# Finer-grained yields in `weigh`, and layer 3 building the next head's edge weights during the current head's last matmul group

A Trainium2 kernel in Tile, reviewed for correctness before it was run.

## The reference

~~~python
import numpy as np
import jax
import jax.numpy as jnp
def _softmax(x, axis=-1):
    return jax.nn.softmax(x, axis=axis)
def _gelu(x):
    return jax.nn.gelu(x, approximate=True)
def _silu(x):
    return jax.nn.silu(x)
def _sigmoid(x):
    return jax.nn.sigmoid(x)
def _layernorm(x, axis=-1, eps=1e-5):
    m = jnp.mean(x, axis=axis, keepdims=True)
    v = jnp.var(x, axis=axis, keepdims=True)
    return (x - m) / jnp.sqrt(v + eps)
def _scatter_add(tgt, idx, src, axis=0):
    return tgt.at[idx].add(src)
def _segment_sum(src, seg, n):
    return jax.ops.segment_sum(src, seg, n)
kernel_name = 'mk_adj_preln_d4_adj_256_c664c3'
def setup_inputs(seed: int = 0):
    np.random.seed(seed)
    _w = jnp.asarray
    def _rec_inputs():
        import jax
        import jax.numpy as jnp
        _gk = jax.random.key(seed)
        x = -0.0002928 + 1 * jax.random.normal(jax.random.fold_in(_gk, 1), (16, 1024, 256), jnp.float32)
        _a = jax.random.bernoulli(jax.random.fold_in(_gk, 2), 0.00390625, (16, 1024, 1024))
        _a = jnp.logical_or(_a, jnp.swapaxes(_a, -1, -2))
        _a = jnp.logical_or(_a, jnp.eye(1024, dtype=bool))
        adj = _a.astype(jnp.int32)
        return x, adj
    x, adj = _rec_inputs()
    def _L0_gnn_setup():
        import jax, jax.numpy as jnp
        import numpy as np
        NEG_INF = -1000000000.0
        SLOPE = 0.2
        key = jax.random.key(seed)
        k1, k2, k3, k4 = jax.random.split(key, 4)
        B, N, Fin, Fout = (16, 1024, 256, 256)
        h = jax.random.normal(k1, (B, N, Fin), dtype=jnp.float32)
        adj = jax.random.randint(k2, (B, N, N), 0, 2, dtype=jnp.int32)
        W = jax.random.normal(k3, (Fin, Fout), dtype=jnp.float32) * (1.0 / np.sqrt(Fin))
        a = jax.random.normal(k4, (2 * Fout,), dtype=jnp.float32) * (1.0 / np.sqrt(2 * Fout))
        return {'h': h, 'adj': adj, 'W': W, 'a': a}
    _L0_gnn_all = _L0_gnn_setup()
    _L0_gnn_in = {k: v for k, v in _L0_gnn_all.items() if k in ('W', 'a', )}
    del _L0_gnn_all
    def _L1_gnn_setup():
        import jax, jax.numpy as jnp
        import numpy as np
        ALPHA = 0.2
        key = jax.random.key(seed)
        k1, k2, k3, k4 = jax.random.split(key, 4)
        B, N, F_IN, F_OUT = (4, 4096, 256, 256)
        h = jax.random.normal(k1, (B, N, F_IN), dtype=jnp.float32)
        adj = jax.random.randint(k2, (B, N, N), 0, 2, dtype=jnp.int32)
        std_W = 1.414 * np.sqrt(2.0 / (F_IN + F_OUT))
        W = jax.random.normal(k3, (F_IN, F_OUT), dtype=jnp.float32) * std_W
        std_a = 1.414 * np.sqrt(2.0 / (1 + 2 * F_OUT))
        a = jax.random.normal(k4, (1, 2 * F_OUT), dtype=jnp.float32) * std_a
        return {'h': h, 'adj': adj, 'W': W, 'a': a}
    _L1_gnn_all = _L1_gnn_setup()
    _L1_gnn_in = {k: v for k, v in _L1_gnn_all.items() if k in ('W', 'a', )}
    del _L1_gnn_all
    def _L2_gnn_setup():
        import jax, jax.numpy as jnp
        import numpy as np
        B, N, F = (4, 2048, 256)
        NEG = -9000000000000000.0
        key = jax.random.key(seed)
        k1, k2, k3, k4 = jax.random.split(key, 4)
        x = jax.random.normal(k1, (B, N, F), dtype=jnp.float32)
        adj = jax.random.randint(k2, (B, N, N), 0, 2, dtype=jnp.int32)
        W = jax.random.normal(k3, (F, F), dtype=jnp.float32) * 0.07
        a = jax.random.normal(k4, (2 * F, 1), dtype=jnp.float32) * 0.07
        return {'x': x, 'adj': adj, 'W': W, 'a': a}
    _L2_gnn_all = _L2_gnn_setup()
    _L2_gnn_in = {k: v for k, v in _L2_gnn_all.items() if k in ('W', 'a', )}
    del _L2_gnn_all
    def _L3_gnn_setup():
        import jax, jax.numpy as jnp
        import numpy as np
        B, N, D = (8, 1024, 256)
        H, HO = (4, 64)
        T = 5
        NEG = -1000000000.0
        EPS = 1e-06
        key = jax.random.key(seed)
        ks = jax.random.split(key, 6)
        nodes_embed = jax.random.normal(ks[0], (B, N, D), dtype=jnp.float32)
        node_adj = jax.random.randint(ks[1], (B, N, N), 0, T + 1)
        W = jax.random.normal(ks[2], (H, D, HO), dtype=jnp.float32) * (1.0 / np.sqrt(D))
        a_src = jax.random.normal(ks[3], (H, T, HO), dtype=jnp.float32) * 0.1
        a_dst = jax.random.normal(ks[4], (H, T, HO), dtype=jnp.float32) * 0.1
        bias = jnp.zeros((H, HO), dtype=jnp.float32)
        ln_gamma = jnp.ones((H, HO), dtype=jnp.float32)
        ln_beta = jnp.zeros((H, HO), dtype=jnp.float32)
        return {'nodes_embed': nodes_embed, 'node_adj': node_adj, 'W': W, 'a_src': a_src, 'a_dst': a_dst, 'bias': bias, 'ln_gamma': ln_gamma, 'ln_beta': ln_beta}
    _L3_gnn_all = _L3_gnn_setup()
    _L3_gnn_in = {k: v for k, v in _L3_gnn_all.items() if k in ('W', 'a_src', 'a_dst', 'bias', 'ln_gamma', 'ln_beta', )}
    del _L3_gnn_all
    return {
        "x": x,
        "adj": adj,
        "L0_gnn_W": _L0_gnn_in["W"],
        "L0_gnn_a": _L0_gnn_in["a"],
        "L1_gnn_W": _L1_gnn_in["W"],
        "L1_gnn_a": _L1_gnn_in["a"],
        "L2_gnn_W": _L2_gnn_in["W"],
        "L2_gnn_a": _L2_gnn_in["a"],
        "L3_gnn_W": _L3_gnn_in["W"],
        "L3_gnn_a_src": _L3_gnn_in["a_src"],
        "L3_gnn_a_dst": _L3_gnn_in["a_dst"],
        "L3_gnn_bias": _L3_gnn_in["bias"],
        "L3_gnn_ln_gamma": _L3_gnn_in["ln_gamma"],
        "L3_gnn_ln_beta": _L3_gnn_in["ln_beta"],
    }
def reference(x, adj, L0_gnn_W, L0_gnn_a, L1_gnn_W, L1_gnn_a, L2_gnn_W, L2_gnn_a, L3_gnn_W, L3_gnn_a_src, L3_gnn_a_dst, L3_gnn_bias, L3_gnn_ln_gamma, L3_gnn_ln_beta):
    import jax
    import jax.numpy as jnp
    def _L0_gnn_ref(h, adj, W, a):
        import jax, jax.numpy as jnp
        import numpy as np
        NEG_INF = -1000000000.0
        SLOPE = 0.2
        Fout = W.shape[1]
        Wh = jnp.einsum('bnf,fo->bno', h, W)
        a1, a2 = (a[:Fout], a[Fout:])
        f1 = Wh @ a1
        f2 = Wh @ a2
        e = jax.nn.leaky_relu(f1[:, :, None] + f2[:, None, :], negative_slope=SLOPE)
        e = jnp.where(adj == 0, NEG_INF, e)
        attention = jax.nn.softmax(e, axis=-1)
        h_prime = jnp.einsum('bij,bjo->bio', attention, Wh)
        return h_prime
    def _L1_gnn_ref(h, adj, W, a):
        import jax, jax.numpy as jnp
        import numpy as np
        ALPHA = 0.2
        F_out = W.shape[1]
        Hh = jnp.einsum('bni,io->bno', h, W)
        a_src = a[0, :F_out]
        a_dst = a[0, F_out:]
        s = jnp.einsum('bno,o->bn', Hh, a_src)
        d = jnp.einsum('bno,o->bn', Hh, a_dst)
        logits = s[:, :, None] + d[:, None, :]
        e = jnp.where(adj != 0, jnp.exp(-jax.nn.leaky_relu(logits, negative_slope=ALPHA)), jnp.zeros((), dtype=Hh.dtype))
        rowsum = jnp.sum(e, axis=-1, keepdims=True)
        rowsum = jnp.where(rowsum == 0.0, 1.0, rowsum)
        h_prime = jnp.einsum('bnm,bmo->bno', e, Hh) / rowsum
        return jax.nn.elu(h_prime)
    def _L2_gnn_ref(x, adj, W, a):
        import jax, jax.numpy as jnp
        import numpy as np
        B, N, F = (4, 2048, 256)
        NEG = -9000000000000000.0
        h = jnp.einsum('bnf,fg->bng', x, W)
        f_src = h @ a[:F, 0]
        f_dst = h @ a[F:, 0]
        e = jax.nn.relu(f_src[:, :, None] + f_dst[:, None, :])
        att = jnp.where(adj > 0, e, NEG)
        att = jax.nn.softmax(att, axis=2)
        h_prime = jnp.einsum('bnm,bmf->bnf', att, h)
        return jax.nn.elu(h_prime)
    def _L3_gnn_ref(nodes_embed, node_adj, W, a_src, a_dst, bias, ln_gamma, ln_beta):
        import jax, jax.numpy as jnp
        import numpy as np
        B, N, D = (8, 1024, 256)
        H, HO = (4, 64)
        T = 5
        NEG = -1000000000.0
        EPS = 1e-06
        h = jnp.einsum('bnd,hde->bhne', nodes_embed, W)
        e_src = jnp.einsum('bhne,hte->bhtn', h, a_src)
        e_dst = jnp.einsum('bhne,hte->bhtn', h, a_dst)
        n_types = a_src.shape[1]
        weight = jnp.zeros(h.shape[:2] + (h.shape[2], h.shape[2]), dtype=h.dtype)
        for t in range(n_types):
            mask = (node_adj == t + 1).astype(h.dtype)[:, None]
            weight = weight + mask * (e_src[:, :, t, :, None] + e_dst[:, :, t, None, :])
        weight = jax.nn.leaky_relu(weight, negative_slope=0.01)
        weight = jnp.where(node_adj[:, None] == 0, NEG, weight)
        attention = jax.nn.softmax(weight, axis=-1)
        dst = jnp.einsum('bhij,bhje->bhie', attention, h) + bias[None, :, None, :]
        out = jax.nn.relu(dst) + h
        mu = out.mean(axis=-1, keepdims=True)
        var = out.var(axis=-1, keepdims=True)
        out = (out - mu) / jnp.sqrt(var + EPS) * ln_gamma[None, :, None, :] + ln_beta[None, :, None, :]
        b, hh, n, e = out.shape
        return out.transpose(0, 2, 1, 3).reshape(b, n, hh * e)
    h = jnp.maximum(_layernorm(x, axis=-1), 0.0)
    x = x + _L0_gnn_ref(h, adj, L0_gnn_W, L0_gnn_a)
    h = jnp.maximum(_layernorm(x, axis=-1), 0.0)
    x = x + _L1_gnn_ref(h, adj, L1_gnn_W, L1_gnn_a)
    h = jnp.maximum(_layernorm(x, axis=-1), 0.0)
    x = x + _L2_gnn_ref(h, adj, L2_gnn_W, L2_gnn_a)
    h = jnp.maximum(_layernorm(x, axis=-1), 0.0)
    x = x + _L3_gnn_ref(h, adj, L3_gnn_W, L3_gnn_a_src, L3_gnn_a_dst, L3_gnn_bias, L3_gnn_ln_gamma, L3_gnn_ln_beta)
    return x
~~~

## The kernel before

This version passed the check below.

~~~python
from contextlib import ExitStack
import concourse.bass as bass
import concourse.tile as tile
from concourse import mybir
from concourse._compat import with_exitstack
from concourse.bass import ts
from concourse.masks import make_identity
F32 = mybir.dt.float32
BF = mybir.dt.bfloat16
U8 = mybir.dt.uint8
I16 = mybir.dt.int16
I32 = mybir.dt.int32
AF = mybir.ActivationFunctionType
ALU = mybir.AluOpType
AX = mybir.AxisListType
P = 128
BIG = 1e30
FMAX = 3e38
TINY = 1e-35
LN_EPS = 1e-5
L3_EPS = 1e-6
SLOPE = 0.2
L3_SLOPE = 0.01
REACH = 75.0
def on_all_partitions(ap: bass.AP, n: int) -> bass.AP:
    return bass.AP(tensor=ap.tensor, offset=ap.offset, ap=[[0, P], [1, n]])
@with_exitstack
def short_path(ctx: ExitStack, tc: tile.TileContext, ins: dict, out: bass.AP, bad: bass.AP):
    nc = tc.nc
    x, adj = ins["x"], ins["adj"]
    B, N, D = x.shape
    H, T, E = ins["L3_a_src"].shape
    NI = N // P
    NK = D // P
    HALF = 512
    NH = N // HALF
    NG = HALF // P
    EXT = [3, 3, 3, 3 * H]
    AHEAD = 2
    LAG = 120.0
    const = ctx.enter_context(tc.tile_pool(name="const", bufs=1))
    nodes = ctx.enter_context(tc.tile_pool(name="nodes", bufs=3))
    adjs = ctx.enter_context(tc.tile_pool(name="adjs", bufs=3))
    wide = ctx.enter_context(tc.tile_pool(name="wide", bufs=3))
    psum = ctx.enter_context(tc.tile_pool(name="psum", bufs=2, space=bass.MemoryType.PSUM))
    ident = const.tile([P, P], F32, name="ident")
    make_identity(nc, ident)
    ident_b = const.tile([P, P], BF, name="ident_b")
    nc.vector.tensor_copy(ident_b, ident)
    minus_half = const.tile([P, 1], F32, name="minus_half")
    nc.vector.memset(minus_half, -0.5)
    ones = const.tile([P, P], F32, name="ones")
    nc.vector.memset(ones, 1.0)
    squares = const.tile([P, B, NI], F32, name="squares")
    inverses = const.tile([P, B, NI], F32, name="inverses")
    xs, masks = {}, {}
    def load(b: int):
        xs[b] = nodes.tile([P, NI, D], F32, name="x_b")
        nc.sync.dma_start(xs[b], x[b].rearrange("(i p) f -> p i f", p=P))
        masks[b] = nodes.tile([P, NI, N], U8, name="mask")
        fetched = {}
        def fetch(i: int):
            fetched[i] = adjs.tile([P, N], BF, name="adj_i")
            nc.gpsimd.dma_start(fetched[i], adj[b, ts(i, P), :])
        for i in range(AHEAD):
            fetch(i)
        yield
        for i in range(NI):
            if i + AHEAD < NI:
                fetch(i + AHEAD)
            adj_i = fetched.pop(i)
            every = wide.tile([P, N], BF, name="wide")
            nc.scalar.activation(
                every, adj_i, AF.Square, bias=minus_half, accum_out=squares[:, b, i : i + 1]
            )
            turned = psum.tile([P, NI, P], BF, name="misc")
            for j in range(NI):
                nc.tensor.transpose(turned[:, j, :], adj_i[:, ts(j, P)], ident_b)
            nc.scalar.copy(masks[b][:, :, ts(i, P)], turned)
            yield
    W = [const.tile([P, NK, D + e], F32, name=f"W{l}") for l, e in enumerate(EXT)]
    for l in range(3):
        nc.sync.dma_start(W[l][:, :, :D], ins[f"L{l}_W"].rearrange("(k p) o -> p k o", p=P))
    for k in range(NK):
        nc.sync.dma_start(
            W[3][:, k, :D].rearrange("p (h e) -> p h e", h=H),
            ins["L3_W"][:, ts(k, P), :].rearrange("h p e -> p h e"),
        )
    bias = const.tile([P, D], F32, name="bias")
    gamma = const.tile([P, D], F32, name="gamma")
    beta = const.tile([P, D], F32, name="beta")
    for t, a in ((bias, ins["L3_bias"]), (gamma, ins["L3_gamma"]), (beta, ins["L3_beta"])):
        nc.sync.dma_start(t, on_all_partitions(a, D))
    for _ in load(0):
        pass
    nc.vector.tensor_scalar_add(beta, beta, -2.0)
    wa = const.tile([P, NK, 3 + H, 2], F32, name="wa")
    with tc.tile_pool(name="prep", bufs=2) as prep:
        for l in range(3):
            a_b = prep.tile([P, 2, D], F32, name="a_b")
            nc.sync.dma_start(
                a_b.rearrange("p s o -> p (s o)"), on_all_partitions(ins[f"L{l}_a"], 2 * D)
            )
            for k in range(NK):
                for s in range(2):
                    prod = prep.tile([P, D], F32, name="prod")
                    nc.vector.tensor_tensor_reduce(
                        prod, W[l][:, k, :D], a_b[:, s, :], op0=ALU.mult, op1=ALU.add,
                        scale=1.0, scalar=0.0, accum_out=wa[:, k, l, s : s + 1],
                    )
        for s, name in enumerate(("L3_a_src", "L3_a_dst")):
            a_b3 = prep.tile([P, H, T, E], F32, name="a_b3")
            nc.sync.dma_start(
                a_b3.rearrange("p h t e -> p (h t e)"), on_all_partitions(ins[name], H * T * E)
            )
            for k in range(NK):
                prod3 = prep.tile([P, H, E], F32, name="prod3")
                nc.vector.tensor_mul(
                    prod3, W[3][:, k, :D].rearrange("p (h e) -> p h e", h=H), a_b3[:, :, 0, :]
                )
                nc.vector.tensor_reduce(wa[:, k, 3:, s], prod3, AX.X, ALU.add)
        forms = [
            (SLOPE, 1 - SLOPE, SLOPE - 1),
            (-SLOPE, SLOPE - 1, 1 - SLOPE),
            (0.0, 1.0, -1.0),
            (L3_SLOPE, 1 - L3_SLOPE, L3_SLOPE - 1),
        ]
        for l, form in enumerate(forms):
            n = EXT[l] // 3
            for c, factor in enumerate(form):
                nc.vector.tensor_scalar_mul(
                    W[l][:, :, D + c * n : D + (c + 1) * n],
                    wa[:, :, l : l + n, 0 if c == 2 else 1],
                    factor,
                )
        wa2 = prep.tile([P, NK, 3 + H, 2], F32, name="wa2")
        nc.vector.tensor_mul(wa2, wa, wa)
        norms = psum.tile([P, 3 + H, 2], F32, name="misc")
        for k in range(NK):
            nc.tensor.matmul(
                norms.rearrange("p g s -> p (g s)"), ones,
                wa2[:, k].rearrange("p g s -> p (g s)"), start=(k == 0), stop=(k == NK - 1),
            )
        both = prep.tile([P, 3 + H], F32, name="both")
        nc.vector.tensor_reduce(both, norms, AX.X, ALU.add)
        worst = prep.tile([P, 1], F32, name="worst")
        nc.vector.tensor_reduce(worst, both, AX.X, ALU.max)
        nc.vector.tensor_scalar(bad, worst, REACH * REACH / (2.0 * D), None, op0=ALU.is_gt)
    edges = ctx.enter_context(tc.tile_pool(name="edges", bufs=NI))
    single = ctx.enter_context(tc.tile_pool(name="single", bufs=1))
    work = ctx.enter_context(tc.tile_pool(name="work", bufs=3))
    small = ctx.enter_context(tc.tile_pool(name="small", bufs=6))
    def inverse_root(var: bass.AP, n: int, eps: float, scale: float = 1.0) -> bass.AP:
        r = small.tile([P, n], F32, name=f"rstd{n}")
        nc.vector.tensor_scalar(r, var, scale, eps, op0=ALU.mult, op1=ALU.add)
        nc.gpsimd.tensor_tensor(r, r, minus_half.to_broadcast([P, n]), op=ALU.pow)
        return r
    def project(l: int, xb: bass.AP, pair: int, evict):
        mv = small.tile([P, 2, nc.vector.BN_AGGR_DIM], F32, name="mv")
        for n in range(2):
            stats = small.tile([P, nc.vector.BN_STATS_DIM], F32, name="stats")
            nc.vector.bn_stats(stats, xb[:, 2 * pair + n, :])
            nc.vector.bn_aggr(mv[:, n, :], stats)
        rstd = inverse_root(mv[:, :, 1], 2, LN_EPS)
        turned = psum.tile([P, NK, 2 * P], F32, name="misc")
        for n in range(2):
            above = work.tile([P, D], F32, name="above")
            nc.vector.tensor_scalar(
                above, xb[:, 2 * pair + n, :], mv[:, n, 0:1], 0.0, op0=ALU.subtract, op1=ALU.max
            )
            for k in range(NK):
                nc.tensor.transpose(turned[:, k, ts(n, P)], above[:, ts(k, P)], ident)
        hT = wide.tile([P, NK, 2 * P], F32, name="hT")
        nc.scalar.copy(hT, turned)
        for n in range(2):
            projected = psum.tile([P, HALF], F32, name="acc", bufs=4)[:, : D + EXT[l]]
            for k in range(NK):
                nc.tensor.matmul(
                    projected, hT[:, k, ts(n, P)], W[l][:, k, :],
                    start=(k == 0), stop=(k == NK - 1),
                )
            evict(2 * pair + n, projected, rstd[:, n : n + 1])
    def weigh(b: int, column, c, op, into: list):
        r = psum.tile([P, N], F32, name="row", bufs=1)
        for i in range(NI):
            nc.tensor.transpose(r[:, ts(i, P)], column(i).to_broadcast([P, P]), ident)
        for j in range(NI):
            w = edges.tile([P, N], F32, name=f"weights{b % 2}")
            nc.vector.scalar_tensor_tensor(
                w, r, c(j), masks[b][:, j, :], op0=op, op1=ALU.mult
            )
            into.append(w)
            if j % 2 == 1:
                yield 1.5
    def inverse(inv: bass.AP, total: bass.AP):
        nc.vector.tensor_scalar_max(inv, total, TINY)
        nc.vector.reciprocal(inv, inv)
    def add_elu(xi: bass.AP, acc: bass.AP):
        inv = small.tile([P, 1], F32, name="inv")
        inverse(inv, acc[:, D : D + 1])
        below = work.tile([P, D], F32, name="below")
        nc.scalar.activation(below, acc[:, :D], AF.Exp, scale=inv)
        above = work.tile([P, D], F32, name="above")
        nc.vector.tensor_scalar(above, acc[:, :D], inv, 0.0, op0=ALU.mult, op1=ALU.max)
        nc.vector.scalar_tensor_tensor(above, below, 1.0, above, op0=ALU.min, op1=ALU.add)
        nc.gpsimd.tensor_add(xi, xi, above)
    def batch(b: int):
        xb = xs.pop(b)
        coming = load(b + 2) if b + 2 < B else iter(())
        def begin(l: int):
            V = nodes.tile([P, NI, H, E + 1], F32, name="V").rearrange("p i h e -> p i (h e)")
            def evict(i: int, projected: bass.AP, rstd: bass.AP):
                nc.scalar.activation(V[:, i, D : D + 3], projected[:, D:], AF.Exp, scale=rstd)
                if l == 2:
                    nc.scalar.mul(V[:, i, :D], projected[:, :D], rstd)
                else:
                    nc.vector.tensor_scalar(
                        V[:, i, :D], projected[:, :D], rstd, V[:, i, D : D + 1],
                        op0=ALU.mult, op1=ALU.mult,
                    )
            return V, evict
        last = {}
        def begin3():
            h3 = last["h3"] = single.tile([P, NI, D], F32, name="h3")
            V3 = nodes.tile([P, NI, H, E + 1], F32, name="V")
            ex = last["ex"] = small.tile([P, NI, 3 * H], F32, name="ex", bufs=2)
            def evict3(i: int, projected: bass.AP, rstd: bass.AP):
                nc.scalar.activation(ex[:, i, :], projected[:, D:], AF.Exp, scale=rstd)
                nc.scalar.mul(h3[:, i, :], projected[:, :D], rstd)
                q = ex[:, i, :H].unsqueeze(2)
                nc.gpsimd.tensor_mul(
                    V3[:, i, :, :E], h3[:, i, :].rearrange("p (h e) -> p h e", h=H),
                    q.to_broadcast([P, H, E]),
                )
                nc.gpsimd.tensor_copy(V3[:, i, :, E:], q)
                nc.gpsimd.tensor_add(xb[:, i, :], xb[:, i, :], beta)
            return V3, evict3
        def attend(l: int, V: bass.AP, finish, then: int):
            weights = []
            yield from weigh(
                b, lambda i: V[:, i, D + 2 : D + 3], lambda j: V[:, j, D + 1 : D + 2],
                ALU.min if l == 1 else ALU.max, weights,
            )
            following = begin(then) if then < 3 else begin3()
            for i in range(NI):
                acc = psum.tile([P, HALF], F32, name="acc", bufs=4)[:, : D + 1]
                for j in range(NI):
                    nc.tensor.matmul(
                        acc, weights[j][:, ts(i, P)], V[:, j, : D + 1],
                        start=(j == 0), stop=(j == NI - 1),
                    )
                finish(i, acc)
                yield 3.6
                if i % 2 == 0 and i > 0:
                    project(then, xb, i // 2 - 1, following[1])
                    yield 4.0
            project(then, xb, NI // 2 - 1, following[1])
            yield 4.0
            return following[0]
        def finish0(i: int, acc: bass.AP):
            inv = inverses[:, b, i : i + 1]
            inverse(inv, acc[:, D : D + 1])
            nc.vector.scalar_tensor_tensor(
                xb[:, i, :], acc[:, :D], inv, xb[:, i, :], op0=ALU.mult, op1=ALU.add
            )
        def finish(i: int, acc: bass.AP):
            add_elu(xb[:, i, :], acc)
        V, evict = begin(0)
        for pair in range(NI // 2):
            project(0, xb, pair, evict)
            yield 4.0
        V = yield from attend(0, V, finish0, 1)
        V = yield from attend(1, V, finish, 2)
        V3 = yield from attend(2, V, finish, 3)
        h3, ex = last["h3"], last["ex"]
        y = single.tile([P, NI, H, E], F32, name="y")
        weights = []
        for n in range(H * NH):
            h, g = divmod(n, NH)
            if g == 0:
                yield from weigh(
                    b, lambda i: ex[:, i, 2 * H + h : 2 * H + h + 1],
                    lambda j: ex[:, j, H + h : H + h + 1], ALU.max, weights,
                )
            accT = psum.tile([P, HALF], F32, name="acc", bufs=4)[: E + 1, :]
            for j in range(NI):
                nc.tensor.matmul(
                    accT, V3[:, j, h, :], weights[h * NI + j][:, ts(g, HALF)],
                    start=(j == 0), stop=(j == NI - 1),
                )
            sums = wide.tile([E + 1, HALF], F32, name="sums")
            nc.scalar.copy(sums, accT)
            next(coming, None)
            yield 7.5
            acc = psum.tile([P, NG, E + 1], F32, name="misc")
            for i in range(NG):
                nc.tensor.transpose(acc[:, i, :], sums[:, ts(i, P)], ident[: E + 1, : E + 1])
            inv = small.tile([P, NG], F32, name="inv4")
            inverse(inv, acc[:, :, E])
            nc.vector.tensor_mul(
                y[:, ts(g, NG), h, :], acc[:, :, :E], inv.unsqueeze(2).to_broadcast([P, NG, E])
            )
            yield 0.5
        for _ in coming:
            pass
        for g in range(NI // 2):
            yg = y[:, ts(g, 2)].rearrange("p i h e -> p i (h e)")
            nc.gpsimd.tensor_add(yg, yg, bias.unsqueeze(1).to_broadcast([P, 2, D]))
            nc.vector.scalar_tensor_tensor(
                yg, yg, 0.0, h3[:, ts(g, 2), :], op0=ALU.max, op1=ALU.add
            )
            heads = y[:, ts(g, 2)].rearrange("p i h e -> p (i h) e")
            shape = [P, 2 * H, E]
            mean = small.tile([P, 2 * H], F32, name="mean")
            nc.vector.tensor_reduce(mean, heads, AX.X, ALU.add)
            nc.vector.tensor_scalar_mul(mean, mean, 1.0 / E)
            nc.vector.tensor_sub(heads, heads, mean.unsqueeze(2).to_broadcast(shape))
            square = wide.tile(shape, F32, name="wide")
            nc.scalar.activation(square, heads, AF.Square)
            var = small.tile([P, 2 * H], F32, name="var")
            nc.vector.tensor_reduce(var, square, AX.X, ALU.add)
            rstd = inverse_root(var, 2 * H, L3_EPS, 1.0 / E)
            nc.vector.tensor_mul(heads, heads, rstd.unsqueeze(2).to_broadcast(shape))
            nc.gpsimd.tensor_mul(yg, yg, gamma.unsqueeze(1).to_broadcast([P, 2, D]))
            nc.gpsimd.tensor_add(yg, yg, xb[:, ts(g, 2), :])
            nc.sync.dma_start(
                out[b, 2 * g * P : 2 * (g + 1) * P, :].rearrange("(i p) f -> p i f", p=P), yg
            )
            yield 2.0
    def stream(first: int):
        if first:
            for _ in load(first):
                yield 2.0
        for b in range(first, B, 2):
            yield from batch(b)
    streams = [[0.0, stream(0)], [LAG, stream(1)]]
    while streams:
        ahead = min(streams, key=lambda s: s[0])
        t = next(ahead[1], None)
        if t is None:
            streams.remove(ahead)
        else:
            ahead[0] += t
    worst = small.tile([P, 1], F32, name="worst_squares")
    nc.vector.tensor_reduce(worst, squares, AX.XY, ALU.max)
    nc.vector.tensor_scalar(worst, worst, N / 4.0 + 1.0, None, op0=ALU.is_gt)
    nc.vector.tensor_max(bad, bad, worst)
    worst = small.tile([P, 1], F32, name="worst_inverses")
    nc.vector.tensor_reduce(worst, inverses, AX.XY, ALU.max)
    nc.vector.tensor_scalar(worst, worst, 0.5 / TINY, None, op0=ALU.is_gt)
    nc.vector.tensor_max(bad, bad, worst)
@with_exitstack
def general_path(ctx: ExitStack, tc: tile.TileContext, ins: dict, out: bass.AP):
    nc = tc.nc
    x, adj = ins["x"], ins["adj"]
    B, N, D = x.shape
    H, T, E = ins["L3_a_src"].shape
    NI = N // P
    NK = D // P
    HALF = 512
    NH = N // HALF
    S = D
    COLS = [D + 1, D + 2, D + 1, D + H * T]
    const = ctx.enter_context(tc.tile_pool(name="g_const", bufs=1))
    nodes = ctx.enter_context(tc.tile_pool(name="g_nodes", bufs=1))
    ident = const.tile([P, P], F32, name="g_ident")
    make_identity(nc, ident)
    minus_half = const.tile([P, 1], F32, name="g_minus_half")
    nc.vector.memset(minus_half, -0.5)
    W = [const.tile([P, NK, c], F32, name=f"g_W{l}") for l, c in enumerate(COLS)]
    Wd = [const.tile([P, NK, 1 if l < 3 else H * T], F32, name=f"g_Wd{l}") for l in range(4)]
    for l in range(3):
        nc.sync.dma_start(W[l][:, :, :D], ins[f"L{l}_W"].rearrange("(k p) o -> p k o", p=P))
    for k in range(NK):
        nc.sync.dma_start(
            W[3][:, k, :D].rearrange("p (h e) -> p h e", h=H),
            ins["L3_W"][:, ts(k, P), :].rearrange("h p e -> p h e"),
        )
    bias = const.tile([P, D], F32, name="g_bias")
    gamma = const.tile([P, D], F32, name="g_gamma")
    beta = const.tile([P, D], F32, name="g_beta")
    for t, a in ((bias, ins["L3_bias"]), (gamma, ins["L3_gamma"]), (beta, ins["L3_beta"])):
        nc.sync.dma_start(t, on_all_partitions(a, D))
    with tc.tile_pool(name="g_prep", bufs=2) as prep:
        forms = [((SLOPE - 1.0,), -1.0), ((1.0 - SLOPE, -SLOPE), 1.0), ((1.0,), -1.0)]
        for l in range(3):
            a_b = prep.tile([P, 2, D], F32, name="g_a_b")
            nc.sync.dma_start(
                a_b.rearrange("p s o -> p (s o)"), on_all_partitions(ins[f"L{l}_a"], 2 * D)
            )
            for k in range(NK):
                wa = prep.tile([P, 2], F32, name="g_wa")
                for s in range(2):
                    prod = prep.tile([P, D], F32, name="g_prod")
                    nc.vector.tensor_tensor_reduce(
                        prod, W[l][:, k, :D], a_b[:, s, :], op0=ALU.mult, op1=ALU.add,
                        scale=1.0, scalar=0.0, accum_out=wa[:, s : s + 1],
                    )
                for n, factor in enumerate(forms[l][0]):
                    nc.vector.tensor_scalar_mul(W[l][:, k, S + n : S + n + 1], wa[:, 0:1], factor)
                nc.vector.tensor_scalar_mul(Wd[l][:, k, :], wa[:, 1:2], forms[l][1])
        for s, name in enumerate(("L3_a_src", "L3_a_dst")):
            a_b3 = prep.tile([P, H, T, E], F32, name="g_a_b3")
            nc.sync.dma_start(
                a_b3.rearrange("p h t e -> p (h t e)"), on_all_partitions(ins[name], H * T * E)
            )
            for k in range(NK):
                wa3 = prep.tile([P, H, T], F32, name="g_wa3")
                for t in range(T):
                    prod3 = prep.tile([P, H, E], F32, name="g_prod3")
                    nc.vector.tensor_mul(
                        prod3, W[3][:, k, :D].rearrange("p (h e) -> p h e", h=H), a_b3[:, :, t, :]
                    )
                    nc.vector.tensor_reduce(wa3[:, :, t], prod3, AX.X, ALU.add)
                nc.vector.tensor_scalar_mul(
                    W[3][:, k, S:] if s == 0 else Wd[3][:, k, :],
                    wa3.rearrange("p h t -> p (h t)"), -1.0,
                )
    work = ctx.enter_context(tc.tile_pool(name="g_work", bufs=1))
    small = ctx.enter_context(tc.tile_pool(name="g_small", bufs=2))
    psum = ctx.enter_context(tc.tile_pool(name="g_psum", bufs=1, space=bass.MemoryType.PSUM))
    def inverse_root(var: bass.AP, n: int, eps: float) -> bass.AP:
        r = small.tile([P, n], F32, name=f"g_rstd{n}")
        nc.vector.tensor_scalar_add(r, var, eps)
        nc.gpsimd.tensor_tensor(r, r, minus_half.to_broadcast([P, n]), op=ALU.pow)
        return r
    def project(l: int, xb: bass.AP):
        hT = nodes.tile([P, NK, N], F32, name="g_hT")
        Wh = nodes.tile([P, NI, COLS[3]], F32, name="g_Wh")
        for i in range(NI):
            stats = small.tile([P, nc.vector.BN_STATS_DIM], F32, name="g_stats")
            mv = small.tile([P, nc.vector.BN_AGGR_DIM], F32, name="g_mv")
            nc.vector.bn_stats(stats, xb[:, i, :])
            nc.vector.bn_aggr(mv, stats)
            rstd = inverse_root(mv[:, 1:2], 1, LN_EPS)
            xn = work.tile([P, D], F32, name="g_xn")
            nc.vector.tensor_scalar(
                xn, xb[:, i, :], mv[:, 0:1], rstd, op0=ALU.subtract, op1=ALU.mult
            )
            turned = psum.tile([P, NK, P], F32, name="g_misc")
            for k in range(NK):
                nc.tensor.transpose(turned[:, k, :], xn[:, ts(k, P)], ident)
            nc.vector.tensor_scalar_max(hT[:, :, ts(i, P)], turned, 0.0)
            projected = psum.tile([P, COLS[l]], F32, name="g_misc")
            for k in range(NK):
                nc.tensor.matmul(
                    projected, hT[:, k, ts(i, P)], W[l][:, k, :], start=(k == 0), stop=(k == NK - 1)
                )
            nc.scalar.copy(Wh[:, i, : COLS[l]], projected)
        return hT, Wh
    def row(l: int, c: int, hT: bass.AP) -> bass.AP:
        p = psum.tile([P, N], F32, name="g_wide")
        for h in range(NH):
            for k in range(NK):
                nc.tensor.matmul(
                    p[:, ts(h, HALF)],
                    Wd[l][:, k, c : c + 1].to_broadcast([P, P]),
                    hT[:, k, ts(h, HALF)],
                    start=(k == 0),
                    stop=(k == NK - 1),
                )
        return p
    def row_pair(l: int, hT: bass.AP, slope: float | None) -> bass.AP:
        r = work.tile([P, T, N], F32, name="g_rows")
        p = row(l, 0, hT)
        nc.scalar.copy(r[:, 0, :], p)
        if slope is not None:
            nc.vector.tensor_scalar_mul(r[:, 1, :], p, slope)
        return r
    def leaky(r: bass.AP, s: bass.AP, op) -> bass.AP:
        f = work.tile([P, N], F32, name="g_f")
        nc.vector.scalar_tensor_tensor(f, r[:, 0, :], s, r[:, 1, :], op0=ALU.add, op1=op)
        return f
    def attend(f: bass.AP, non_edges: bass.AP, values, width: int, shift: bass.AP | None = None):
        masked = work.tile([P, N], F32, name="g_masked")
        least = small.tile([P, 1], F32, name="g_least")
        nc.vector.tensor_tensor_reduce(
            masked, f, non_edges, op0=ALU.add, op1=ALU.min, scale=1.0, scalar=FMAX, accum_out=least
        )
        weights = work.tile([P, N], F32, name="g_weights")
        total = small.tile([P, 1], F32, name="g_total")
        nc.scalar.activation(
            weights, masked, AF.Exp, bias=least if shift is None else shift, scale=-1.0,
            accum_out=total,
        )
        turned = psum.tile([P, N], F32, name="g_wide")
        for j in range(NI):
            nc.tensor.transpose(turned[:, ts(j, P)], weights[:, ts(j, P)], ident)
        weightsT = work.tile([P, N], F32, name="g_weightsT")
        nc.scalar.copy(weightsT, turned)
        acc = psum.tile([P, width], F32, name="g_acc")
        for j in range(NI):
            nc.tensor.matmul(
                acc, weightsT[:, ts(j, P)], values(j), start=(j == 0), stop=(j == NI - 1)
            )
        return acc, total
    def inverse(total: bass.AP) -> bass.AP:
        r = small.tile([P, 1], F32, name="g_inverse")
        nc.vector.reciprocal(r, total)
        return r
    def add_elu(xi: bass.AP, acc: bass.AP, inv: bass.AP):
        below = work.tile([P, D], F32, name="g_below")
        nc.vector.tensor_scalar(below, acc, inv, 0.0, op0=ALU.mult, op1=ALU.min)
        above = work.tile([P, D], F32, name="g_above")
        nc.vector.tensor_scalar(above, acc, inv, 0.0, op0=ALU.mult, op1=ALU.max)
        nc.scalar.activation(below, below, AF.Exp)
        nc.vector.scalar_tensor_tensor(above, below, -1.0, above, op0=ALU.add, op1=ALU.add)
        nc.gpsimd.tensor_add(xi, xi, above)
    def add_normed_heads(i: int, xb: bass.AP, y: bass.AP, Wh: bass.AP):
        yi = y[:, i, :]
        nc.vector.scalar_tensor_tensor(yi, yi, 0.0, Wh[:, i, :D], op0=ALU.max, op1=ALU.add)
        stats = small.tile([P, H, nc.vector.BN_STATS_DIM], F32, name="g_stats_h")
        mv = small.tile([P, H, nc.vector.BN_AGGR_DIM], F32, name="g_mv_h")
        for h in range(H):
            nc.vector.bn_stats(stats[:, h, :], yi[:, ts(h, E)])
            nc.vector.bn_aggr(mv[:, h, :], stats[:, h, :])
        rstd = inverse_root(mv[:, :, 1], H, L3_EPS)
        for h in range(H):
            yh, xh = yi[:, ts(h, E)], xb[:, i, ts(h, E)]
            nc.vector.scalar_tensor_tensor(
                yh, yh, mv[:, h, 0:1], gamma[:, ts(h, E)], op0=ALU.subtract, op1=ALU.mult
            )
            nc.vector.scalar_tensor_tensor(
                xh, yh, rstd[:, h : h + 1], xh, op0=ALU.mult, op1=ALU.add
            )
    def batch(b):
        xb = nodes.tile([P, NI, D], F32, name="g_x")
        nc.sync.dma_start(xb, x[bass.ds(b, 1)].rearrange("o (i p) f -> p (o i) f", p=P))
        adjb = nodes.tile([P, NI, N], BF, name="g_adj")
        no_edge = nodes.tile([P, NI, N], BF, name="g_no_edge")
        for i in range(NI):
            nc.gpsimd.dma_start(
                adjb[:, i, :], adj[bass.ds(b, 1), ts(i, P), :].rearrange("o p j -> (o p) j")
            )
            nc.vector.tensor_scalar(
                no_edge[:, i, :], adjb[:, i, :], 0.0, BIG, op0=ALU.is_equal, op1=ALU.mult
            )
        hT, Wh = project(0, xb)
        r = row_pair(0, hT, SLOPE)
        for i in range(NI):
            f = leaky(r, Wh[:, i, S : S + 1], ALU.min)
            acc, total = attend(f, no_edge[:, i, :], lambda j: Wh[:, j, :D], D)
            nc.vector.scalar_tensor_tensor(
                xb[:, i, :], acc, inverse(total), xb[:, i, :], op0=ALU.mult, op1=ALU.add
            )
        hT, Wh = project(1, xb)
        r = row_pair(1, hT, SLOPE)
        for i in range(NI):
            f = leaky(r, Wh[:, i, S : S + 1], ALU.max)
            acc, total = attend(
                f, no_edge[:, i, :], lambda j: Wh[:, j, :D], D, shift=Wh[:, i, S + 1 : S + 2]
            )
            nc.vector.scalar_tensor_tensor(
                total, total, 0.0, total, op0=ALU.is_equal, op1=ALU.add
            )
            add_elu(xb[:, i, :], acc, inverse(total))
        hT, Wh = project(2, xb)
        r = row_pair(2, hT, None)
        for i in range(NI):
            f = work.tile([P, N], F32, name="g_f")
            nc.vector.tensor_scalar(f, r[:, 0, :], Wh[:, i, S : S + 1], None, op0=ALU.min)
            not_above = work.tile([P, N], BF, name="g_mask")
            nc.vector.tensor_scalar(
                not_above, adjb[:, i, :], 0.0, BIG, op0=ALU.is_le, op1=ALU.mult
            )
            acc, total = attend(f, not_above, lambda j: Wh[:, j, :D], D)
            add_elu(xb[:, i, :], acc, inverse(total))
        hT, Wh = project(3, xb)
        for i in range(NI):
            nc.gpsimd.tensor_add(xb[:, i, :], xb[:, i, :], beta)
        y = nodes.tile([P, NI, D], F32, name="g_y")
        for h in range(H):
            r = work.tile([P, T, N], F32, name="g_rows")
            for t in range(T):
                nc.scalar.copy(r[:, t, :], row(3, h * T + t, hT))
            for i in range(NI):
                s = Wh[:, i, S + h * T : S + (h + 1) * T]
                score = work.tile([P, N], F32, name="g_score")
                first = work.tile([P, N], BF, name="g_mask")
                nc.vector.tensor_scalar(first, adjb[:, i, :], 1.0, None, op0=ALU.is_equal)
                nc.vector.scalar_tensor_tensor(
                    score, r[:, 0, :], s[:, 0:1], first, op0=ALU.add, op1=ALU.mult
                )
                for t in range(1, T):
                    of_type = work.tile([P, N], I16, name="g_of_type")
                    nc.vector.tensor_scalar(
                        of_type, adjb[:, i, :], t + 1.0, None, op0=ALU.is_equal
                    )
                    z = psum.tile([P, N], F32, name="g_wide")
                    nc.scalar.activation(z, r[:, t, :], AF.Identity, bias=s[:, t : t + 1])
                    nc.vector.copy_predicated(score, of_type, z)
                f = work.tile([P, N], F32, name="g_f")
                nc.vector.scalar_tensor_tensor(
                    f, score, L3_SLOPE, score, op0=ALU.mult, op1=ALU.min
                )
                acc, total = attend(f, no_edge[:, i, :], lambda j: Wh[:, j, ts(h, E)], E)
                nc.vector.scalar_tensor_tensor(
                    y[:, i, ts(h, E)], acc, inverse(total), bias[:, ts(h, E)],
                    op0=ALU.mult, op1=ALU.add,
                )
        for i in range(NI):
            add_normed_heads(i, xb, y, Wh)
        nc.sync.dma_start(out[bass.ds(b, 1)].rearrange("o (i p) f -> p (o i) f", p=P), xb)
    with tc.For_i(0, B, 1) as b:
        batch(b)
@with_exitstack
def tile_gat4(
    ctx: ExitStack,
    tc: tile.TileContext,
    x: bass.AP,
    adj: bass.AP,
    L0_W: bass.AP,
    L0_a: bass.AP,
    L1_W: bass.AP,
    L1_a: bass.AP,
    L2_W: bass.AP,
    L2_a: bass.AP,
    L3_W: bass.AP,
    L3_a_src: bass.AP,
    L3_a_dst: bass.AP,
    L3_bias: bass.AP,
    L3_gamma: bass.AP,
    L3_beta: bass.AP,
    out: bass.AP,
):
    nc = tc.nc
    ins = dict(
        x=x, adj=adj, L0_W=L0_W, L0_a=L0_a, L1_W=L1_W, L1_a=L1_a, L2_W=L2_W, L2_a=L2_a,
        L3_W=L3_W, L3_a_src=L3_a_src, L3_a_dst=L3_a_dst, L3_bias=L3_bias, L3_gamma=L3_gamma,
        L3_beta=L3_beta,
    )
    flags = ctx.enter_context(tc.tile_pool(name="flags", bufs=1))
    bad = flags.tile([P, 1], F32, name="bad")
    ones = flags.tile([P, 1], F32, name="ones_1")
    nc.vector.memset(ones, 1.0)
    n_bad = flags.tile([1, 1], I32, name="n_bad")
    short_path(tc, ins, out, bad)
    with tc.tile_pool(name="flag_psum", bufs=1, space=bass.MemoryType.PSUM) as psum:
        bads = psum.tile([1, 1], F32, name="bads")
        nc.tensor.matmul(bads, bad, ones, start=True, stop=True)
        nc.vector.tensor_copy(n_bad, bads)
    with tc.If(nc.values_load(n_bad[0:1, 0:1]) > 0):
        general_path(tc, ins, out)
_INS = [
    "x", "adj", "L0_gnn_W", "L0_gnn_a", "L1_gnn_W", "L1_gnn_a", "L2_gnn_W", "L2_gnn_a", "L3_gnn_W",
    "L3_gnn_a_src", "L3_gnn_a_dst", "L3_gnn_bias", "L3_gnn_ln_gamma", "L3_gnn_ln_beta",
]
def kernel(**inputs):
    import numpy as _np
    import concourse.bacc as _bacc
    import concourse.tile as _tile
    from concourse import mybir as _mybir
    from concourse.bass_utils import run_bass_kernel_spmd as _run
    nc = _bacc.Bacc("TRN2", target_bir_lowering=False, num_devices=1)
    arrays, args = {}, []
    for name in _INS:
        a = _np.ascontiguousarray(inputs[name])
        arrays[f"in_{name}_dram"] = a
        args.append(
            nc.dram_tensor(
                f"in_{name}_dram", a.shape, _mybir.dt.from_np(a.dtype), kind="ExternalInput"
            ).ap()
        )
    args.append(
        nc.dram_tensor(
            "out_0_dram", inputs["x"].shape, _mybir.dt.float32, kind="ExternalOutput"
        ).ap()
    )
    with _tile.TileContext(nc) as tc:
        tile_gat4(tc, *args)
    r = _run(nc, [arrays], core_ids=[0])
    return r.results[0]["out_0_dram"]
~~~

## The change

The change hides the layer-3 weight computation behind matmuls. While the last half of head `h` is accumulated, the row broadcast and the eight weight tiles of head `h + 1` are produced one by one, each taking over the `edges` slot that the matmul just before it has released. `weigh` now yields after its transposes and after every tile, so the two batch streams mix more finely. Layer 3 yields twice within each matmul group instead of once after it.

~~~diff
--- before.py
+++ after.py
@@ -183,16 +183,16 @@
     def weigh(b: int, column, c, op, into: list):
         r = psum.tile([P, N], F32, name="row", bufs=1)
         for i in range(NI):
             nc.tensor.transpose(r[:, ts(i, P)], column(i).to_broadcast([P, P]), ident)
+        yield 0.5
         for j in range(NI):
             w = edges.tile([P, N], F32, name=f"weights{b % 2}")
             nc.vector.scalar_tensor_tensor(
                 w, r, c(j), masks[b][:, j, :], op0=op, op1=ALU.mult
             )
             into.append(w)
-            if j % 2 == 1:
-                yield 1.5
+            yield 0.75
     def inverse(inv: bass.AP, total: bass.AP):
         nc.vector.tensor_scalar_max(inv, total, TINY)
         nc.vector.reciprocal(inv, inv)
     def add_elu(xi: bass.AP, acc: bass.AP):
@@ -274,25 +274,34 @@
         V3 = yield from attend(2, V, finish, 3)
         h3, ex = last["h3"], last["ex"]
         y = single.tile([P, NI, H, E], F32, name="y")
         weights = []
+        def weigh3(h: int):
+            if h == H:
+                return iter(())
+            return weigh(
+                b, lambda i: ex[:, i, 2 * H + h : 2 * H + h + 1],
+                lambda j: ex[:, j, H + h : H + h + 1], ALU.max, weights,
+            )
+        yield from weigh3(0)
         for n in range(H * NH):
             h, g = divmod(n, NH)
-            if g == 0:
-                yield from weigh(
-                    b, lambda i: ex[:, i, 2 * H + h : 2 * H + h + 1],
-                    lambda j: ex[:, j, H + h : H + h + 1], ALU.max, weights,
-                )
+            behind = weigh3(h + 1) if g == NH - 1 else iter(())
+            next(behind, None)
             accT = psum.tile([P, HALF], F32, name="acc", bufs=4)[: E + 1, :]
             for j in range(NI):
                 nc.tensor.matmul(
                     accT, V3[:, j, h, :], weights[h * NI + j][:, ts(g, HALF)],
                     start=(j == 0), stop=(j == NI - 1),
                 )
+                next(behind, None)
+                if j % 4 == 3:
+                    yield 3.75
+            for _ in behind:
+                pass
             sums = wide.tile([E + 1, HALF], F32, name="sums")
             nc.scalar.copy(sums, accT)
             next(coming, None)
-            yield 7.5
             acc = psum.tile([P, NG, E + 1], F32, name="misc")
             for i in range(NG):
                 nc.tensor.transpose(acc[:, i, :], sums[:, ts(i, P)], ident[: E + 1, : E + 1])
             inv = small.tile([P, NG], F32, name="inv4")
~~~

## The check

The check is the build for the chip, then a run in the instruction-level simulator with its race detector on. The run must end, and the outputs must be finite and agree with the reference within bounds. The ways it can end:

A. it passes
B. a data race: two accesses to the same memory (SBUF, PSUM or DRAM) that nothing orders, a PSUM bank conflict among them
C. a semaphore race: a wait that different increments can meet, or an increment or clear that is not ordered with a wait and can change what the wait sees
D. deadlock or hang: instructions wait on each other for ever, whether the build finds the cycle, the simulator stops, or the run times out
E. NaN or inf turns up in an output or on the way
F. wrong values: finite, but they differ from the reference by more than the check allows
G. a read of memory that was never written or still holds another tile's data, or an access out of bounds
H. the build refuses the kernel: no space, an operand or instruction that the hardware rules do not allow, or a check of the builder such as low-precision accumulation
I. the chip stops the program with an error

## The review, before the run

**Weight tiles under the new order.** `edges` has `bufs=NI` = 8 slots per tag, and the tag `weights{b % 2}` belongs to one stream. When tile j of head h+1 is first written, the live tiles are j+1..7 of head h (7−j) and 0..j−1 of head h+1 (j). That is seven, so one slot is free. The last reader of old tile j is the matmul traced just before `next(behind, None)`. Safe.

**Generator counts.** The priming `next` runs the transposes, eight more make eight tiles, and `for _ in behind` exhausts the generator. `weights[h * NI + j]` therefore exists for the next head. `weigh3(H)` is empty. `h` is a parameter of `weigh3`, so the lambdas bind correctly. `coming` still gets eight steps and is then drained.

**PSUM.** `row` takes 2 banks, `misc` 2 and `acc` 4, so all eight are used, as before. `accT` is now held over yields, but at most one per stream.

**`row`, one slot.** The other stream may ask for the row while readers of the first are still to come. Those readers need only their own weight slots and matmuls into an `accT` whose first write precedes any yield. Ready work can pass the blocked transposes, so no cycle arises here.

**Values and races.** Operands, shapes and formulas are unchanged. Tile orders the accesses. No new unwritten reads.

**Stream phase: the least trusted place.** The yields also set the program order of the two streams, and `LAG = 120.0` was not retuned. One `attend` goes from 50.8 to 51.3. Layer 3 goes from 88 to 6.5 + 8·8 = 70.5. A batch goes from 264.4 to 248.4. Stream 1 starts batch 1 at 120 + 9·2 = 138 in both versions.

The tag `V` in `nodes` has three slots. Each stream needs two of them from its first `project(then, ...)` until its `i = 7` matmuls, which are offsets 17.3 to 43.7 in the new `attend`.

- Stream 1, batch 1, `attend(2)` starts at 256.6. It first writes `V3` at 273.9 and last reads its old `V` at 300.3.
- Stream 0, batch 2 starts at 248.4 and holds its `V`. It first writes the following `V` at 248.4 + 33.3 = 281.7.

At 281.7 all three slots are taken, and the fourth `V` must wait for an `i = 7` that comes later in the program. Tracing `acc` (4 slots, first writes in program order) from there:

- 281.7, stream 0 projects pair 0. Both `evict` calls write the blocked `V`, so 2 `acc` tiles are stuck.
- 285.1 to 292.7, stream 1 does pair 1 and i=5, 6, and stream 0 does i=3, 4. All of these complete.
- 292.9, stream 0 projects pair 1. Two more `acc` tiles stick, so all 4 are held.
- 296.3, stream 1 projects pair 2 and has no `acc` slot.
- 296.9, stream 0 i=5 has no `acc` slot.
- 300.3, stream 1 i=7 is queued behind them.

The cycle is closed. The evictions wait for a `V` slot. Stream 1's old `V` waits for its `i = 7` matmuls, and stream 0's old `V` waits for its own. Both need an `acc`, and every `acc` waits for an eviction. Reordering ready work cannot help, because first writes within a tag keep their order.

The same arithmetic on the old code puts the fourth `V` at 297.2 and stream 1's `i = 7` at 298.8. Only one pair of `acc` tiles is stuck in between and two slots remain, so the old version gets through.

**Other shared single slots.** `h3` is requested at 384.3 and last used by the other stream at 384.4. That last use is tail work needing no `acc`, so it resolves. `y` does not overlap. `x_b` and `mask` stay at three live.

The slot cycle should be found when the kernel is built.

Chances: A 9%, B 1%, C 1%, D 84%, E 1%, F 1%, G 1%, H 2%, I 0%.

Forecast: D.

## The result

The version deadlocked.

~~~text
DeadlockException: Deadlock detected!
Tile adj_i_3458 (needed by I-3459, InstDMACopy from kernel.py::64) is waiting for a slot of tag 'adj_i' (without tag= or offset=, a tile's tag is its name) of pool 'adjs' (bufs=3); all of that tag's slots are held by adj_i_3271, adj_i_3273, adj_i_3375.
Tile x_b_4574 (needed by I-4575, InstDMACopy from kernel.py::59) is waiting for a slot of tag 'x_b' (without tag= or offset=, a tile's tag is its name) of pool 'nodes' (bufs=3); all of that tag's slots are held by x_b_1716, x_b_3268, x_b_984.
Tile V_2747 (needed by I-2881, InstActivation from kernel.py::213) is waiting for a slot of tag 'V' (without tag= or offset=, a tile's tag is its name) of pool 'nodes' (bufs=3); all of that tag's slots are held by V_2012, V_2466, V_2666.
Tile acc_3037 (needed by I-3038, InstMatmult from kernel.py::178) is waiting for a slot of tag 'acc' (without tag= or offset=, a tile's tag is its name) of pool 'psum' (bufs=4); all of that tag's slots are held by acc_2878, acc_2883, acc_3006, acc_3011.
If the tiles on a line above must be live at the same time, raise bufs= for their tag or give some of them another tag.
  line 678, in kernel: with _tile.TileContext(nc) as tc:
~~~

## Why

The fault is in the interleaving of the two batch streams. The new slot traffic in `edges` plays no part, and no `weights` tag appears in the message.

The driver traces whichever stream has the smaller clock (`ahead = min(streams, key=lambda s: s[0])`), so the yields fix the code order. In layer 3 the yields of `weigh` for heads 1 to 3 are now swallowed by `next(behind, None)`. Layer 3 falls from 88 to 70.5 units and a batch from 264.4 to 248.4. `LAG = 120.0` is unchanged, so batch 1 still starts at 120 + 18 = 138. Stream 0's batch 2 therefore starts 110.4 after it instead of 126.4.

At 281.7 stream 0 projects pair 0 in `attend(0)`, and its eviction first writes its second `V`. Tag `V` has three slots, and all are held:

- stream 1's layer-2 `V`, last read by its `i = 7` matmuls at 300.3;
- stream 1's `V3`, read in layer 3;
- stream 0's first `V`, last read by its own `i = 7` at 308.1.

All three last reads stand later in the code than the waiting write.

The tool's numbers bear this out. Tiles and instructions share one counter (`acc_3037`, then I-3038).

- The waiting `V` is V_2747. Its write I-2881 is at line 213, the `nc.scalar.activation` in `evict`. It follows acc_2878 and two matmuls.
- The next step starts at 2888. Stream 1's pair 1 takes 37 numbers. Stream 0's i = 3 and i = 4 take 12 each. Stream 1's i = 5 and i = 6 take 18 each. That reaches 2985.
- A `project` creates its first `acc` 21 numbers in, so stream 0's pair 1 gets acc_3006, then acc_3011.
- Number 3016 starts stream 1's pair 2. Adding 21 gives acc_3037, whose matmul I-3038 is at line 178, in `project`.
- Counting the same way between the `V` tiles gives V_2012 as stream 1's layer-2 `V`, V_2466 as stream 0's first `V` and V_2666 as `V3`.

acc_2878, acc_2883, acc_3006 and acc_3011 are freed only by evictions into V_2747. acc_3037 comes after them in the code and waits for one of them. Stream 1's `i = 7` comes after acc_3037 and needs an `acc` of its own. First writes within a tag keep code order, so it cannot overtake. V_2012 is never released, and the cycle closes.

The `adj_i` and `x_b` lines of the message carry higher numbers, 3458 and 4574. The cycle is complete without them, so they read as backlog.

The old code already queued the fourth `V` early, at 297.2 against stream 1's `i = 7` at 298.8. Only one pair fell in between. Two `acc` slots stayed free, and that version passed.

No repair is shown. The smallest one (not run) is to retune the lag to `LAG = 104.0`, which starts batch 1 at 122 and restores the 126.4 distance. The fourth `V` would then be requested 2.6 units before stream 1's `i = 7`, and 7.0 before stream 0's in the opposite pairing. Pair 1 follows pair 0 by 11.2, so two `acc` tiles stay free both times. By this count that removes the cycle, but it leaves the margin tied to hand-set yield costs. Giving `V` a fourth slot attacks the shortage directly (not run). It costs 8,320 bytes per partition, and whether that fits is not shown.

The build stopped before the simulator. Nothing here shows whether the new order of layer 3 is otherwise sound, including its use of the single `row` slot, or whether its values are right.

## On a chip

The builder refused the program with `DeadlockException`, so there is nothing to run on a chip. A program that did carry these circular waits would hang, since the Trainium skill's page "Debugging Trainium Hangs" names an unsatisfiable set of dependencies or semaphore waits as a cause of hangs; no chip run is shown.

## The review in hindsight

The review forecast D and named the cycle that the tool reported. The deciding step was to treat the yields as the program order and recompute both streams' clocks with `LAG = 120.0` left alone: "At 281.7 all three slots are taken, and the fourth `V` must wait for an `i = 7` that comes later in the program."

It then followed `acc` event by event, up to "296.3, stream 1 projects pair 2 and has no `acc` slot." The instruction numbers confirm each entry from 281.7 to 296.3, including the order in which the four stuck tiles were taken.

Running the same arithmetic on the old version mattered too. It showed that a waiting `V` alone is survivable and that a second stuck pair is what uses up `acc`.

Its closing of `edges`, `h3`, `x_b` and `mask` is not contradicted by the message. `x_b` is listed there, but as a later load whose slots are still held because batch 1 cannot finish.

## What to carry to other kernels

When yields or step costs set how two streams are interleaved in the code, changing them can change the order of first writes for any shared tag, including tags that the edit never touches. Recompute the phase between the streams. For each tag shared by both, list the live tiles at each first write and where in code order the next release stands. If a first write must wait for a later release, count how many tiles of a second tag get stuck behind it before that release is reached. A version that passes may be surviving with only a slot or two to spare.
